# A change to a kernel

A Trainium2 kernel in raw Bass. Each change is traced through the code before it is run; then its result is given, and at the end why.

## The inputs

From the reference program:

~~~python
kernel_name = 'mk_xattn_ffn_d2_seqx_r4_f005d8'
~~~

The reference program's inputs, by name, type and shape:

~~~text
x: float32 [4, 512, 512]
ctx_1024: float32 [4, 512, 256]
L0_xattn_Wq: float32 [512, 2048]
L0_xattn_Wk: float32 [256, 2048]
L0_xattn_Wv: float32 [256, 2048]
L0_xattn_Wo: float32 [2048, 512]
L0_xattn_gq: float32 [128]
L0_xattn_gk: float32 [128]
L0_ffn_SU_ug: float32 [512]
L0_ffn_SU_dp: float32 [2048]
L0_ffn_Wscale_ug: float32 [4096]
L0_ffn_Wscale_dp: float32 [512]
L0_ffn_W_up: float32 [2048, 512]
L0_ffn_W_gate: float32 [2048, 512]
L0_ffn_W_down: float32 [512, 2048]
L1_xattn_in_proj_w: float32 [512, 256]
L1_xattn_conv_w: float32 [512, 4]
L1_xattn_conv_b: float32 [512]
L1_xattn_x_proj_w: float32 [48, 512]
L1_xattn_dt_proj_w: float32 [512, 16]
L1_xattn_dt_proj_b: float32 [512]
L1_xattn_A_log: float32 [512, 16]
L1_xattn_D: float32 [512]
L1_ffn_Wr: float32 [16, 512]
L1_ffn_bias: float32 [16]
L1_ffn_Wg: float32 [16, 512, 256]
L1_ffn_Wu: float32 [16, 512, 256]
L1_ffn_Wd: float32 [16, 256, 512]
L1_ffn_sWg: float32 [512, 256]
L1_ffn_sWu: float32 [512, 256]
L1_ffn_sWd: float32 [256, 512]
~~~

## The kernel

This version passes the check below. Parts that the changes do not touch are left out, as marked.

~~~python
from contextlib import ExitStack
import concourse.bass as bass
from concourse import mybir
F32 = mybir.dt.float32
F32R = mybir.dt.float32r
ALU = mybir.AluOpType
ACT = mybir.ActivationFunctionType
AX_X = mybir.AxisListType.X
P = 128
B = 4
S = 512
TB = S // P
DIM = 512
KD = DIM // P
CD = 256
KC = CD // P
# ... lines 17 to 19 left out
    def __init__(self, eng, sem, base=0):
        self.eng, self.sem, self.base, self.n = eng, sem, base, 0
# ... lines 22 to 39 left out
    def sb(self, name, shape, dt=F32):
        return self.stack.enter_context(self.nc.sbuf_tensor(f"{self.stage}_{name}", shape, dt))
# ... lines 42 to 46 left out
    def ps(self, name, shape, dt=F32):
        return self.stack.enter_context(self.nc.psum_tensor(f"{self.stage}_{name}", shape, dt))
    def sem(self, name):
        self.sems.append(self.nc.alloc_semaphore(f"{self.stage}_{name}"))
        return self.sems[-1]
# ... lines 52 to 56 left out
def split_product(pe, out, lhs, rhs, start, stop):
    (lh, ll), (rh, rl) = lhs, rhs
    pe.matmul(out, lh, rh, start=start, stop=False)
    pe.matmul(out, lh, rl, start=False, stop=False)
    return pe.matmul(out, ll, rh, start=False, stop=stop)
# ... lines 62 to 72 left out
def stage_norm(nc, stage, xs, xT, ident, x=None, ctx=None, ctxT=None, rowsout=None):
    with Scope(nc, stage) as m:
        ident_sb = m.sb("ident", [P, P])
        normed = [m.sb(f"normed{i}", [P, TB, DIM]) for i in range(2)]
# ... lines 77 to 85 left out
        s_ident = m.sem("ident_in")
        s_x = [m.sem(f"x_in{b}") for b in range(B)]
        s_dve = m.sem("dve_steps")
        s_normed, s_tr, s_hi, s_lo = m.sem("normed"), m.sem("transposed"), m.sem("hi"), m.sem("lo")
# ... lines 90 to 195 left out
def stage_attention(nc, xs, xT, ctxT, Wq, Wk, Wv, Wo, gq, gk, W_gate, W_up, guT, ident):
    D = P
# ... lines 198 to 202 left out
    scale = D ** -0.5
# ... lines 204 to 210 left out
    with Scope(nc, "att") as m:
        ident_sb = m.sb("ident", [P, P])
# ... lines 213 to 281 left out
        with m.block() as block:
# ... lines 283 to 480 left out
            def _(act):
# ... lines 482 to 484 left out
                def q_parts(j, h):
                    bank = ps_w[(2, 0)[h]]
                    act.wait_ge(s_q, 2 * j + h + 1)
                    act.copy(qT[:, 0, h, :], bank[:, :]).then_inc(s_qhi, 1)
                    act.activation(qsq[:, h, :], bank[:, :], ACT.Square).then_inc(s_qsq, 1)
                def kt_hi(j, h):
                    act.wait_ge(s_kt, 2 * j + h + 1)
                    act.activation(kT[:, 0, h, :], ps_w[1 + h][:, :], ACT.Copy, scale=gain[:, 0:1]).then_inc(s_kthi, 1)
                def v_hi(j, half):
                    act.wait_ge(s_v, 2 * j + half + 1)
                    act.copy(v[:, 0, 2 * half:2 * half + 2, :], ps_w[half][:, :]).then_inc(s_vhi, 1)
                def exp(i, n):
                    act.wait_ge(s_max, 8 * i + n + 1)
                    act.activation(probs[:, n, :], ps_s[n % 2][:, :], ACT.Exp, bias=bias[:, n:n + 1],
                                   scale=rq[:, n:n + 1], accum_out=sums[:, n:n + 1]).then_inc(s_exp, 1)
                def pt_hi(i, b, h, k):
                    n = (TB + 1) * h + k
                    act.wait_ge(s_pt, TURNS * i + n + 1)
                    act.copy(pT[:, 0, k, :], ps_pt[(b + n) % 2][:, :, :]).then_inc(s_pthi, 1)
                def ffn_hi(hp, i, b):
                    act.wait_ge(s_pt, TURNS * i + TB + 1)
                    act.wait_ge(s_fst, 16 * (i + 1))
                    act.copy(fT[:, 0, :, :], ps_pt[(b + TB) % 2][:, :, :]).then_inc(s_fhi, 1)
                def o_hi(i, h):
                    act.wait_ge(s_pv, 2 * i + h + 1)
                    act.copy(oT[:, 0, h, :], ps_o[:, :]).then_inc(s_ohi, 1)
# ... lines 511 to 617 left out
            def _(dve):
                def split_w(own, hp, cols):
                    dve.wait_ge(s_raw, 48 * (hp + 1))
                    own.after(dve.tensor_copy(w[:, 0, cols], raw[:, cols]))
                    dve.tensor_tensor(w[:, 1, cols], raw[:, cols], w[:, 0, cols].bitcast(F32),
# ... lines 623 to 645 left out
                def scale_k(j):
                    dve.wait_ge(s_rk, j + 1)
                    for n in range(TB * HP):
                        t, h = divmod(n, HP)
# ... lines 650 to 659 left out
                def v_lo(j, half):
                    dve.wait_ge(s_vhi, 2 * j + half + 1)
                    rows = slice(2 * half, 2 * half + 2)
                    dve.tensor_tensor(v[:, 1, rows, :], ps_w[half][:, :].rearrange("p (a n) -> p a n", a=2),
# ... lines 664 to 693 left out
                dve.scalar_tensor_tensor(gain[:, :], gains[:, 0:1], scale, gains[:, 1:2], ALU.mult,
# ... lines 695 to 778 left out
STATES = 16
RANK = 16
ET = DIM // P
def stage_prep(nc, xs, uT0, hs, wdT, W_down, Wscale_dp, SU, ctxT, in_proj, conv_w, conv_b, x_proj, dt_proj, dt_bias,
               u_d, delta_d, du_d, bc_d, ident, had):
    INTER = W_down.shape[1]
    NB = INTER // P
    AG = NB // KD
    DN = KD * AG
    LEVELS = NB.bit_length() - 1
    assert LEVELS % 2 == 0
# ... lines 790 to 796 stand in the diff
        had_r = m.sb("had", [P, P], F32R)
# ... lines 798 to 804 stand in the diff
        dt_raw = m.sb("dt_raw", [P, ET, RANK])
        inT = m.sb("inT", [P, 2, KC, DIM], F32R)
        xT = m.sb("xT", [P, ET, NX])
        dtT = m.sb("dtT", [RANK, DIM])
# ... lines 809 to 811 left out
        cx = [m.sb(f"cx{i}", [P, 2, KC, S], F32R) for i in range(2)]
        conv = [m.sb(f"conv{i}", [P, S]) for i in range(CONVS)]
        us = [m.sb(f"u{i}", [P, ET, S]) for i in range(US)]
        dbl = m.sb("dbl", [NX, S])
        mag = m.sb("mag", [P, ET, S])
        soft = m.sb("soft", [P, ET, S])
        relu = [m.sb(f"relu{i}", [P, ET, S]) for i in range(2)]
        du = m.sb("du", [P, ET, S])
# ... lines 820 to 823 left out
        newton = m.sb("newton", [P, TB])
        rstd = m.sb("rstd", [P, TB])
# ... lines 826 to 837 stand in the diff
        s_dr, s_dout, s_bf = m.sem("down_rotated"), m.sem("down_out"), m.sem("butterflies")
        s_wst = m.sem("down_stored")
        s_t, s_te, s_tl = m.sem("turned"), m.sem("turned_out"), m.sem("turned_lo")
        s_cx = [m.sem(f"cx_in{i}") for i in range(2)]
        s_x, s_conv, s_u, s_dve = m.sem("x"), m.sem("conv"), m.sem("u"), m.sem("dve_steps")
        s_d, s_dbl = m.sem("dbl_made"), m.sem("dbl_copied")
        s_z, s_mag, s_relu = m.sem("z"), m.sem("mag_done"), m.sem("relu_done")
        s_ex, s_soft, s_delta, s_du = m.sem("exp_done"), m.sem("ln_done"), m.sem("delta_done"), m.sem("du_done")
        s_st = [m.sem(f"stored_{n}") for n in ("bc", "delta", "du")]
        s_ust = [m.sem(f"stored_u{i}") for i in range(US)]
        s_rs, s_nrm, s_tr, s_nT = m.sem("rstd_done"), m.sem("normed"), m.sem("transposed"), m.sem("transposed_out")
        s_rot, s_rhi, s_rlo = m.sem("rotated"), m.sem("rotated_hi"), m.sem("rotated_lo")
        with m.block() as block:
# ... lines 851 to 857 stand in the diff
                    sp.dma_start(cx[b % 2][:, :, :, :].bitcast(F32), ctxT[b]).then_inc(s_cx[b % 2], 16)
                def store_u(b):
                    sp.wait_ge(s_u, ET * (b + 1))
                    sp.dma_start(u_d[b], us[b % US][:, :, :]).then_inc(s_ust[b % US], 16)
                def store_bc(b):
                    sp.wait_ge(s_dbl, b + 1)
                    sp.dma_start(bc_d[b], dbl[RANK:NX, :]).then_inc(s_st[0], 16)
                def store_delta(b):
                    sp.wait_ge(s_delta, b + 1)
                    sp.dma_start(delta_d[b], relu[b % 2][:, :, :]).then_inc(s_st[1], 16)
                    sp.wait_ge(s_du, b + 1)
                    sp.dma_start(du_d[b], du[:, :, :]).then_inc(s_st[2], 16)
                def store_last_delta(t):
                    sp.wait_ge(s_delta, B + t)
                    sp.dma_start(delta_d[B - 1, :, t, :], relu[(B - 1) % 2][:, t, :]).then_inc(s_st[1], 16)
                    sp.wait_ge(s_du, B + t)
                    sp.dma_start(du_d[B - 1, :, t, :], du[:, t, :]).then_inc(s_st[2], 16)
# ... lines 875 to 914 stand in the diff
                for q in s_st[1:]:
                    sp.wait_ge(q, 16 * (B - 1 + ET))
                for i in range(US):
                    sp.wait_ge(s_ust[i], 16 * len(range(i, B, US)))
                sp.wait_ge(s_wst, 16 * KD)
            @block.tensor
            def _(pe):
                def turn_down(n):
# ... lines 923 to 974 stand in the diff
                def step_size(b, t):
                    n = b * ET + t
                    if t == 0:
# ... lines 978 to 1035 stand in the diff
                    if t == 0:
                        act.wait_ge(s_rs, 1)
                    if t >= 2:
                        act.wait_ge(s_tr, t - 1)
                    act.activation(normed[t % 2], xs[:, t, :], ACT.Identity, bias=shift[:, t:t + 1],
                                   scale=rstd[:, t:t + 1]).then_inc(s_nrm, 1)
# ... lines 1042 to 1060 stand in the diff
                    if b >= US and t == 0:
                        act.wait_ge(s_ust[b % US], 16 * (b // US))
                        act.wait_ge(s_du, b - US + 1)
                    act.activation(us[b % US][:, t, :], conv[n % CONVS][:, :], ACT.Silu, bias=cb[:, t:t + 1]).then_inc(s_u, 1)
                def low_rank(b):
                    act.wait_ge(s_d, b + 1)
                    if b:
                        act.wait_ge(s_st[0], 16 * b)
                        act.wait_ge(s_z, ET * b)
                    act.copy(dbl[:, :], ps_d[0:NX, :]).then_inc(s_dbl, 1)
                def parts(b, t):
                    n = b * ET + t
                    act.wait_ge(s_z, n + 1)
                    if b and t == 0:
                        act.wait_ge(s_soft, b)
                    act.activation(mag[:, t, :], ps_z[n % 2][:, :], ACT.Abs, bias=db[:, t:t + 1]).then_inc(s_mag, 1)
                    if b >= 2 and t == 0:
                        act.wait_ge(s_st[1], 16 * (b - 1))
                        act.wait_ge(s_du, b - 1)
                    act.activation(relu[b % 2][:, t, :], ps_z[n % 2][:, :], ACT.Relu, bias=db[:, t:t + 1]).then_inc(s_relu, 1)
                def decline(b):
                    act.wait_ge(s_mag, ET * (b + 1))
                    act.activation(mag[:, :, :], mag[:, :, :], ACT.Exp, scale=-1.0).then_inc(s_ex, 1)
                def softplus(b):
                    act.wait_ge(s_ex, b + 1)
                    if b:
                        act.wait_ge(s_delta, b)
                    if b < B - 1:
                        act.activation(soft[:, :, :], mag[:, :, :], ACT.Ln, bias=1.0).then_inc(s_soft, 1)
# ... lines 1090 to 1144 stand in the diff
                        for two, op in ((0, ALU.add), (1, ALU.subtract)):
                            pool.tensor_tensor(d_v[:, :, two, :], s_v[:, :, 0, :], s_v[:, :, 1, :], op).then_inc(s_bf, 1)
            @block.vector
            def _(dve):
                own = Steps(dve, s_dve)
                def spread():
# ... lines 1151 to 1156 left out
                    own.after(dve.tensor_scalar(var_eps[:, :], meanvar[:, :, 1], LN_EPS, None, ALU.add))
                    newton_rsqrt(dve, own, rstd[:, :], var_eps[:, :], guess[:, :], newton[:, :])
                    dve.scalar_tensor_tensor(shift[:, :], meanvar[:, :, 0], -1.0, rstd[:, :], ALU.mult,
# ... lines 1160 to 1166 stand in the diff
                        dve.tensor_scalar(hs[:, 0, k, :], had_f[:, :], su[:, k:k + 1], None, ALU.mult).then_inc(s_hs, 1)
# ... lines 1168 to 1188 stand in the diff
                        ins = dve.scalar_tensor_tensor(c[:, j:S], x[:, 0:S - j], taps[:, t, i:i + 1], c[:, j:S], ALU.mult, ALU.add)
                        if j < TAPS - 1:
                            own.after(ins)
# ... lines 1192 to 1240 stand in the diff
    BLOCKS = INTER // P
    ALL = B * BLOCKS
    CHUNK = 4
    UNITS = BLOCKS * ET
    GU, ROWS, RING, BANKS = 3, 3, 4, 2
    DELTAS, DUS = 6, 8
    LAG = CHUNK - 1
    SC = DIM ** -0.5
    assert BLOCKS == STATES
    def unit(q):
        p, k = divmod(q, UNITS)
# ... lines 1252 to 1256 left out
    with Scope(nc, "mix") as m:
        ident_sb = m.sb("ident", [P, P])
# ... lines 1259 to 1271 left out
        work = [m.sb(f"work{i}", [P, DIM]) for i in range(2)]
        normT = m.sb("normT", [P, KD, S])
        uT = [uT0, m.sb("uT1", [P, 2, KD, S], F32R)]
        gu = [m.sb(f"gu{i}", [P, 2, 2, KD, P], F32R) for i in range(GU)]
        wd = [m.sb(f"wd{i}", [P, CHUNK, DIM]) for i in range(2)]
        sil = [m.sb(f"sil{i}", [P, S]) for i in range(2)]
        hT = [m.sb(f"hT{i}", [P, CHUNK, S]) for i in range(2)]
        delta = [m.sb(f"delta{i}", [P, S]) for i in range(DELTAS)]
        du = [m.sb(f"du{i}", [P, S]) for i in range(DUS)]
# ... lines 1281 to 1283 left out
        ps_g = [m.ps(f"gate{i}", [P, S]) for i in range(2)]
        ps_u = m.ps("up", [P, S])
        ps_y = m.ps("down", [P, DIM])
        state = [m.ps(f"state{i}", [P, S]) for i in range(BANKS)]
        spare = [m.ps(f"spare{i}", [P, DIM]) for i in range(2)]
# ... lines 1289 to 1302 left out
        s_nrm, s_tr, s_nT = m.sem("normed"), m.sem("transposed"), m.sem("transposed_out")
        s_rot, s_rhi, s_rlo = m.sem("rotated"), m.sem("rotated_hi"), m.sem("rotated_lo")
        s_skip, s_yd = m.sem("skipped"), m.sem("skip_added")
        s_z, s_gat, s_gt, s_res = m.sem("z_done"), m.sem("gated"), m.sem("gated_turned"), m.sem("res_done")
        with m.block() as block:
            @block.sync
            def _(sp):
# ... lines 1310 to 1317 left out
                def load_rows(g):
                    b, n = divmod(g, STATES)
                    if g >= ROWS:
                        sp.wait_ge(s_term, (g - ROWS + 1) * ET)
                    for j in range(2):
                        src = bc_d[b, j * STATES + n:j * STATES + n + 1, :]
# ... lines 1324 to 1326 left out
                def load_delta(i):
                    if i >= DELTAS:
                        sp.wait_ge(s_decay, last_unit(i - DELTAS) + 1)
                    sp.dma_start(delta[i % DELTAS][:, :], delta_d[i // ET, :, i % ET, :]).then_inc(s_delta[i % DELTAS], 16)
                def load_du(i):
                    if i >= DUS:
                        sp.wait_ge(s_drive, last_unit(i - DUS) + 1)
                    sp.dma_start(du[i % DUS][:, :], du_d[i // ET, :, i % ET, :]).then_inc(s_du[i % DUS], 16)
# ... lines 1335 to 1348 left out
                sp.dma_start(wsc[:, :], Wscale_ug.rearrange("(n p) -> p n", p=P), allow_slow_non_contiguous=True).then_inc(s_const, 16)
                sp.dma_start(sud[:, :], SU_dp.rearrange("(n p) -> p n", p=P), allow_slow_non_contiguous=True).then_inc(s_const, 16)
# ... lines 1351 to 1353 left out
                sp.dma_start(ident_sb[:, :], ident).then_inc(s_const, 16)
                sp.dma_start(d[:, :], skip.rearrange("(t p) -> p t", p=P), allow_slow_non_contiguous=True).then_inc(s_const, 16)
# ... lines 1356 to 1361 left out
                for s in range(ALL):
                    b, j = divmod(s, BLOCKS)
# ... lines 1364 to 1386 left out
            def _(pe):
                def gate(n):
                    b, j = divmod(n, BLOCKS)
                    w, x = gu[n % GU], uT[b % 2]
                    pe.wait_ge(s_gu[n % GU], 16 * (n // GU + 1))
                    if j == 0 and b:
                        pe.wait_ge(s_rlo, KD * b)
                    if n >= 2:
                        pe.wait_ge(s_silu, n - 1)
                    for k in range(KD):
                        mm = split_product(pe, ps_g[n % 2][:, :], (w[:, 0, 0, k, :], w[:, 0, 1, k, :]),
                                           (x[:, 0, k, :], x[:, 1, k, :]), k == 0, k == KD - 1)
                    mm.then_inc(s_gate, 1)
                def up(n):
# ... lines 1401 to 1403 left out
                    for k in range(KD):
                        mm = split_product(pe, ps_u[:, :], (w[:, 1, 0, k, :], w[:, 1, 1, k, :]),
                                           (x[:, 0, k, :], x[:, 1, k, :]), k == 0, k == KD - 1)
                    mm.then_inc(s_up, 1)
                def down(n):
                    c, t = divmod(n, TB)
# ... lines 1410 to 1415 left out
                    for k in range(CHUNK):
                        mm = pe.matmul(ps_y[:, :], hT[c % 2][:, k, tok], wd[c % 2][:, k, :], start=(k == 0), stop=(k == CHUNK - 1))
                    mm.then_inc(s_y, 1)
                def turn(b, t):
                    pe.wait_ge(s_nrm, TB * (b - 1) + t + 1)
                    if t >= 2:
                        pe.wait_ge(s_nT, TB * (b - 1) + t - 1)
                    elif b >= 2:
                        pe.wait_ge(s_rlo, KD * (b - 1))
                        if b >= 3:
                            pe.wait_ge(s_res, TB * (b - 2))
                    for k in range(KD):
                        tr = pe.transpose(spare[t % 2][:, k * P:(k + 1) * P], work[t % 2][:, k * P:(k + 1) * P], ident_sb[:, :])
                    tr.then_inc(s_tr, 1)
                def rotate(b, o):
                    if o < 2:
                        pe.wait_ge(s_nT, TB * b)
                    else:
                        pe.wait_ge(s_rlo, KD * (b - 1) + o - 1)
                    for k in range(KD):
                        g = 0 if hadamard_sign(k, o) > 0 else 1
                        mm = pe.matmul(spare[o % 2][:, :], hs[:, g, k, :], normT[:, k, :], start=(k == 0), stop=(k == KD - 1))
                    mm.then_inc(s_rot, 1)
                def turn_gated(b, t):
                    if t == 0:
                        pe.wait_ge(s_gat, ET * (b + 1))
                    if t < 2:
                        if b + 2 < B:
                            pe.wait_ge(s_rlo, KD * (b + 2))
                        elif b:
# ... lines 1446 to 1448 left out
                    for e in range(ET):
                        tr = pe.transpose(spare[t % 2][:, e * P:(e + 1) * P], y[b % 2][e][:, t * P:(t + 1) * P], ident_sb[:, :])
                    tr.then_inc(s_gt, 1)
# ... lines 1452 to 1456 left out
                for s in range(ALL):
                    b, j = divmod(s, BLOCKS)
# ... lines 1459 to 1463 left out
                    if b + 1 < B:
                        if j == 4:
                            turn(b + 1, 0)
                            turn(b + 1, 1)
                        if j == 5:
                            turn(b + 1, 2)
# ... lines 1470 to 1490 left out
            def _(act):
                def decay(q):
# ... lines 1493 to 1502 left out
                    act.activation(state[q % BANKS][:, :], delta[i % DELTAS][:, :], ACT.Exp,
                                   scale=a[:, t, n:n + 1]).then_inc(s_decay, 1)
                def silu(n):
# ... lines 1506 to 1509 left out
                    act.activation(sil[n % 2][:, :], ps_g[n % 2][:, :], ACT.Silu, scale=wsc[:, at:at + 1]).then_inc(s_silu, 1)
                def norm(b, t):
                    if t == 0:
                        act.wait_ge(s_rs, b)
                    if t >= 2:
                        act.wait_ge(s_tr, TB * (b - 1) + t - 1)
                    elif b >= 2:
                        act.wait_ge(s_yd, ET * (b - 2) + t + 3)
                    act.activation(work[t % 2][:, :], xs[:, b * TB + t, :], ACT.Identity, bias=shift[:, t:t + 1],
                                   scale=rstd[:, t:t + 1]).then_inc(s_nrm, 1)
                def turned(b, t):
# ... lines 1521 to 1523 left out
                    act.copy(normT[:, :, t * P:(t + 1) * P],
                             spare[t % 2][:, :].rearrange("p (k n) -> p k n", k=KD)).then_inc(s_nT, 1)
                def rotated(b, o):
                    act.wait_ge(s_rot, KD * (b - 1) + o + 1)
                    if b >= 2:
                        act.wait_ge(s_up, BLOCKS * (b - 1))
                    act.activation(uT[b % 2][:, 0, o, :], spare[o % 2][:, :], ACT.Copy, scale=SC).then_inc(s_rhi, 1)
                def z(b, t):
# ... lines 1532 to 1540 left out
                    act.activation(work[t % 2][:, :], xs[:, b * TB + t, :], ACT.Silu, bias=shift[:, c:c + 1],
                                   scale=rstd[:, c:c + 1]).then_inc(s_z, 1)
# ... lines 1543 to 1703 left out
                def rotated_lo(b, o):
                    dve.wait_ge(s_rhi, KD * (b - 1) + o + 1)
                    dve.scalar_tensor_tensor(uT[b % 2][:, 1, o, :], spare[o % 2][:, :], SC,
                                             uT[b % 2][:, 0, o, :].bitcast(F32), ALU.mult, ALU.subtract).then_inc(s_rlo, 1)
# ... lines 1708 to 1775 left out
def stage_shared_router(nc, xs, x, xT, gate_w, up_w, down_w, Wr, bias, ident, iota, before, token, plan):
    N = B * TB
# ... lines 1778 to 1786 left out
        ident_sb = m.sb("ident", [P, P])
        iota_sb = m.sb("iota", [P, P])
        before_sb = m.sb("before", [P, P])
# ... lines 1790 to 1826 left out
        pair = m.ps("pair", [P, 2, N, EXPERTS])
# ... lines 1828 to 1830 left out
        ps_t = bank[:, 0:KD * EXPERTS].rearrange("p (k e) -> p k e", k=KD)
        ps_l = bank[:, 0:N * EXPERTS].rearrange("p (n e) -> p n e", n=N)
        ps_s = bank[:, 0:EVEN]
        ps_c, ps_r = pair[:, 0, :, :], pair[:, 1, :, :]
        s_in = m.sem("in")
        s_t, s_whi, s_wlo, s_l = m.sem("turned"), m.sem("w_hi"), m.sem("w_lo"), m.sem("logits_done")
        s_st = m.sem("stored")
# ... lines 1838 to 2070 left out
        ident_sb = m.sb("ident", [P, P])
# ... lines 2072 to 2076 left out
        xT = [m.sb(f"xT{i}", [P, 2, KD, P], F32R) for i in range(2)]
# ... lines 2078 to 2080 left out
        ps_x = [m.ps(f"x{i}", [P, KD, P]) for i in range(2)]
# ... lines 2082 to 2096 left out
        s_st = m.sem("stored")
# ... lines 2098 to 2271 left out
        s_first, s_sum, s_st = m.sem("first_added"), m.sem("summed"), m.sem("stored")
# ... lines 2273 to 2310 left out
    normT = scratch("normT", (B, P, 2, KD, S))
# ... lines 2312 to 2314 left out
    u_d, delta_d, du_d = (scratch(n, (B, P, ET, S)) for n in ("u_d", "delta_d", "du_d"))
    bc_d = scratch("bc_d", (B, 2 * STATES, S))
# ... lines 2317 to 2326 left out
            uT0 = f.sb("uT0", [P, 2, KD, S], F32R)
            hs = f.sb("hs", [P, 2, KD, P])
# ... lines 2329 to 2365 left out
~~~

## The check

Each version is built for the chip and then run in the instruction-level simulator with its race detector on. The run must end, and the outputs must be finite and agree with the reference within bounds. A version can fail by a data race, a semaphore race, a deadlock, NaN or inf, wrong values, a read of memory that it has not written, or a refusal by the build. The simulator fills memory that was never written with NaN and refuses most reads of bytes that still belong to an earlier tile.

## Change 1, to the kernel above

~~~diff
--- before.py
+++ after.py
@@ -790,7 +790,7 @@
     NX = RANK + 2 * STATES
     TAPS = conv_w.shape[1]
     SC = DIM ** -0.5
-    CONVS, US = 4, 3
+    CONVS, US, WR = 4, 3, 3
     with Scope(nc, "prep") as m:
         ident_sb = m.sb("ident", [P, P])
         had_f = m.sb("had_f", [P, P])
@@ -798,7 +798,7 @@
         su = m.sb("su", [P, KD])
         dscale = m.sb("dscale", [P, KD])
         dsc = m.sb("dsc", [P, KD])
-        wraw = [m.sb(f"wraw{k}", [P, INTER]) for k in range(KD)]
+        wraw = [m.sb(f"wraw{k}", [P, INTER]) for k in range(WR)]
         dT = m.sb("dT", [P, 2, 2, DIM], F32R)
         half = m.sb("half", [P, INTER])
         x_raw = m.sb("x_raw", [NX, DIM])
@@ -826,12 +826,12 @@
         shift = m.sb("shift", [P, TB])
         in_raw = relu[0][:, :, 0:CD]
         normed = [relu[1][:, i, :] for i in range(2)]
-        normT = soft
-        ps_x = [m.ps(f"x{i}", [P, S]) for i in range(3)]
+        normT = m.sb("normT", [P, KD, S])
+        ps_x = [m.ps(f"x{i}", [P, S]) for i in range(2)]
         ps_d = m.ps("dbl_ps", [P, S])
         ps_z = [m.ps(f"z{i}", [P, S]) for i in range(2)]
-        turned = [m.ps(f"turned{i}", [P, DIM]) for i in range(2)]
-        s_dsin, s_ident, s_hin, s_su, s_in = (m.sem(f"{n}_in") for n in ("dscale", "ident", "had", "su", "weights"))
+        ps_t, ps_r, ps_n = m.ps("down_turned", [P, DIM]), m.ps("down_rotated", [P, DIM]), m.ps("first_turned", [P, DIM])
+        s_dsin, s_ident, s_hin, s_su, s_in, s_iin = (m.sem(f"{n}_in") for n in ("dscale", "ident", "had", "su", "weights", "in_proj"))
         s_had, s_hs, s_dsc = m.sem("had_rounded"), m.sem("had_signed"), m.sem("dscale_done")
         s_wraw = [m.sem(f"wraw_in{k}") for k in range(KD)]
         s_ws, s_dt, s_dhi, s_dlo = m.sem("w_scaled"), m.sem("down_turned"), m.sem("down_hi"), m.sem("down_lo")
@@ -851,7 +851,9 @@
             @block.sync
             def _(sp):
                 def load_down(k):
-                    sp.dma_start(wraw[k][:, :], W_down[k * P:(k + 1) * P, :]).then_inc(s_wraw[k], 16)
+                    if k >= WR:
+                        sp.wait_ge(s_wst, 16 * (k - WR + 1))
+                    sp.dma_start(wraw[k % WR][:, :], W_down[k * P:(k + 1) * P, :]).then_inc(s_wraw[k], 16)
                 def load_ctx(b):
                     if b >= 2:
                         sp.wait_ge(s_x, ET * (b - 1))
@@ -875,40 +877,40 @@
                 def store_down(k):
                     sp.wait_ge(s_bf, 2 * LEVELS * (k + 1))
                     sp.dma_start(wdT[:, :, k * P:(k + 1) * P],
-                                 wraw[k][:, :].rearrange("p (a n) -> p a n", n=P)).then_inc(s_wst, 16)
-                load_down(0)
-                sp.dma_start(dscale[:, :], Wscale_dp.rearrange("(k p) -> p k", p=P), allow_slow_non_contiguous=True).then_inc(s_dsin, 16)
+                                 wraw[k % WR][:, :].rearrange("p (a n) -> p a n", n=P)).then_inc(s_wst, 16)
+                sp.dma_start(in_raw, in_proj.rearrange("(t p) d -> p t d", p=P)).then_inc(s_iin, 16)
+                sp.dma_start(ident_sb[:, :], ident).then_inc(s_ident, 16)
                 sp.dma_start(had_f[:, :], had).then_inc(s_hin, 16)
                 sp.dma_start(su[:, :], SU.rearrange("(k p) -> p k", p=P), allow_slow_non_contiguous=True).then_inc(s_su, 16)
-                sp.dma_start(ident_sb[:, :], ident).then_inc(s_ident, 16)
-                load_down(1)
-                sp.dma_start(in_raw, in_proj.rearrange("(t p) d -> p t d", p=P)).then_inc(s_in, 16)
-                load_down(2)
+                sp.dma_start(dscale[:, :], Wscale_dp.rearrange("(k p) -> p k", p=P), allow_slow_non_contiguous=True).then_inc(s_dsin, 16)
+                load_down(0)
                 sp.dma_start(x_raw[:, :], x_proj).then_inc(s_in, 16)
                 sp.dma_start(dt_raw[:, :, :], dt_proj.rearrange("(t p) r -> p t r", p=P)).then_inc(s_in, 16)
+                load_ctx(0)
                 sp.dma_start(taps[:, :, :], conv_w.rearrange("(t p) r -> p t r", p=P)).then_inc(s_in, 16)
                 sp.dma_start(cb[:, :], conv_b.rearrange("(t p) -> p t", p=P), allow_slow_non_contiguous=True).then_inc(s_in, 16)
                 sp.dma_start(db[:, :], dt_bias.rearrange("(t p) -> p t", p=P), allow_slow_non_contiguous=True).then_inc(s_in, 16)
-                load_down(3)
-                load_ctx(0)
+                load_down(1)
                 load_ctx(1)
+                load_down(2)
                 load_ctx(2)
                 store_u(0)
                 store_down(0)
                 store_bc(0)
                 load_ctx(3)
+                load_down(3)
                 store_u(1)
+                store_down(1)
                 store_bc(1)
-                store_down(1)
                 store_delta(0)
                 store_u(2)
+                store_bc(2)
                 store_down(2)
-                store_bc(2)
                 store_delta(1)
                 store_u(3)
-                store_down(3)
                 store_bc(3)
                 store_delta(2)
+                store_down(3)
                 for t in range(ET):
                     store_last_delta(t)
                 sp.wait_ge(s_st[0], 16 * B)
@@ -923,52 +925,69 @@
                     k, g = divmod(n, AG)
                     if g == 0:
                         pe.wait_ge(s_ws, k + 1)
-                    if n >= 2:
-                        pe.wait_ge(s_dlo, n - 1)
+                    if n:
+                        pe.wait_ge(s_dlo, n)
                     for i in range(KD):
                         a = g * KD + i
-                        tr = pe.transpose(turned[n % 2][:, i * P:(i + 1) * P], wraw[k][:, a * P:(a + 1) * P], ident_sb[:, :])
+                        tr = pe.transpose(ps_t[:, i * P:(i + 1) * P], wraw[k % WR][:, a * P:(a + 1) * P], ident_sb[:, :])
                     tr.then_inc(s_dt, 1)
                 def rotate_down(n):
                     pe.wait_ge(s_dlo, n + 1)
-                    if n >= 2:
-                        pe.wait_ge(s_dout, n - 1)
-                    pe.matmul(ps_z[n % 2][:, :], had_r[:, :], dT[:, n % 2, 0, :], start=True, stop=False)
-                    pe.matmul(ps_z[n % 2][:, :], had_r[:, :], dT[:, n % 2, 1, :], start=False, stop=True).then_inc(s_dr, 1)
+                    if n:
+                        pe.wait_ge(s_dout, n)
+                    pe.matmul(ps_r[:, :], had_r[:, :], dT[:, n % 2, 0, :], start=True, stop=False)
+                    pe.matmul(ps_r[:, :], had_r[:, :], dT[:, n % 2, 1, :], start=False, stop=True).then_inc(s_dr, 1)
                 def turn(t):
                     pe.wait_ge(s_nrm, t + 1)
-                    if t >= 2:
-                        pe.wait_ge(s_nT, t - 1)
+                    if t:
+                        pe.wait_ge(s_nT, t)
                     for k in range(KD):
-                        tr = pe.transpose(ps_x[t % 2][:, k * P:(k + 1) * P], normed[t % 2][:, k * P:(k + 1) * P], ident_sb[:, :])
+                        tr = pe.transpose(ps_n[:, k * P:(k + 1) * P], normed[t % 2][:, k * P:(k + 1) * P], ident_sb[:, :])
                     tr.then_inc(s_tr, 1)
                 def rotate(o):
                     if o == 0:
                         pe.wait_ge(s_hs, 2 * KD)
                         pe.wait_ge(s_nT, TB)
-                    if o == KD - 1:
-                        pe.wait_ge(s_rlo, 1)
+                    else:
+                        pe.wait_ge(s_rlo, o)
                     for k in range(KD):
                         g = 0 if hadamard_sign(k, o) > 0 else 1
-                        mm = pe.matmul(ps_x[o % 3][:, :], hs[:, g, k, :], normT[:, k, :], start=(k == 0), stop=(k == KD - 1))
+                        mm = pe.matmul(ps_n[:, :], hs[:, g, k, :], normT[:, k, :], start=(k == 0), stop=(k == KD - 1))
                     mm.then_inc(s_rot, 1)
+                def turn_input(k):
+                    if k:
+                        pe.wait_ge(s_tl, k)
+                    for t in range(ET):
+                        tr = pe.transpose(ps_d[:, t * P:(t + 1) * P], in_raw[:, t, k * P:(k + 1) * P], ident_sb[:, :])
+                    tr.then_inc(s_t, 1)
+                def turn_rank():
+                    pe.wait_ge(s_in, 16 * 5)
+                    pe.wait_ge(s_tl, KC)
+                    for t in range(ET):
+                        tr = pe.transpose(ps_d[:, t * NX:(t + 1) * NX], x_raw[:, t * P:(t + 1) * P], ident_sb[0:NX, 0:NX])
+                    tr.then_inc(s_t, 1)
+                def turn_dt():
+                    pe.wait_ge(s_te, KC + 1)
+                    for t in range(ET):
+                        tr = pe.transpose(ps_d[0:RANK, t * P:(t + 1) * P], dt_raw[:, t, :], ident_sb[:, :])
+                    tr.then_inc(s_t, 1)
                 def channels(n):
                     b, t = divmod(n, ET)
                     if t == 0:
                         pe.wait_ge(s_cx[b % 2], 16 * (b // 2 + 1))
-                    if n >= 3:
-                        pe.wait_ge(s_conv, n - 2)
-                    elif n == 0:
-                        pe.wait_ge(s_rlo, KD)
+                    if n >= 2:
+                        pe.wait_ge(s_conv, n - 1)
                     cols = slice(t * P, (t + 1) * P)
                     for k in range(KC):
-                        mm = split_product(pe, ps_x[n % 3][:, :], (inT[:, 0, k, cols], inT[:, 1, k, cols]),
+                        mm = split_product(pe, ps_x[n % 2][:, :], (inT[:, 0, k, cols], inT[:, 1, k, cols]),
                                            (cx[b % 2][:, 0, k, :], cx[b % 2][:, 1, k, :]), k == 0, k == KC - 1)
                     mm.then_inc(s_x, 1)
                 def low_rank(b):
                     pe.wait_ge(s_u, ET * (b + 1))
                     if b:
                         pe.wait_ge(s_dbl, b)
+                    else:
+                        pe.wait_ge(s_te, KC + 2)
                     for t in range(ET):
                         mm = pe.matmul(ps_d[0:NX, :], xT[:, t, :], us[b % US][:, t, :], start=(t == 0), stop=(t == ET - 1))
                     mm.then_inc(s_d, 1)
@@ -978,58 +997,47 @@
                         pe.wait_ge(s_dbl, b + 1)
                     if n >= 2:
                         pe.wait_ge(s_relu, n - 1)
-                    else:
-                        pe.wait_ge(s_dout, DN)
                     pe.matmul(ps_z[n % 2][:, :], dtT[:, t * P:(t + 1) * P], dbl[0:RANK, :], start=True,
                               stop=True).then_inc(s_z, 1)
                 pe.wait_ge(s_ident, 16)
-                for t in range(TB):
-                    turn(t)
+                pe.wait_ge(s_iin, 16)
+                turn_input(0)
+                turn(0)
+                turn_input(1)
+                turn(1)
+                turn(2)
                 turn_down(0)
+                turn_rank()
+                turn(3)
+                turn_dt()
+                pe.wait_ge(s_had, 1)
+                rotate_down(0)
                 turn_down(1)
-                pe.wait_ge(s_had, 1)
-                for n in range(DN):
-                    rotate_down(n)
-                    if n + 2 < DN:
-                        turn_down(n + 2)
-                    if n in (1, 4, 7, 10):
-                        rotate((n - 1) // 3)
-                    if n == 5:
-                        pe.wait_ge(s_in, 16 * 6)
-                        for t in range(ET):
-                            tr = pe.transpose(ps_d[:, t * P:(t + 1) * P], in_raw[:, t, 0:P], ident_sb[:, :])
-                        tr.then_inc(s_t, 1)
-                    if n == 8:
-                        pe.wait_ge(s_tl, 1)
-                        for t in range(ET):
-                            tr = pe.transpose(ps_d[:, t * P:(t + 1) * P], in_raw[:, t, P:2 * P], ident_sb[:, :])
-                        tr.then_inc(s_t, 1)
-                    if n == 11:
-                        pe.wait_ge(s_tl, KC)
-                        for t in range(ET):
-                            tr = pe.transpose(ps_d[:, t * NX:(t + 1) * NX], x_raw[:, t * P:(t + 1) * P], ident_sb[0:NX, 0:NX])
-                        tr.then_inc(s_t, 1)
-                    if n == 13:
-                        pe.wait_ge(s_te, KC + 1)
-                        for t in range(ET):
-                            tr = pe.transpose(ps_d[0:RANK, t * P:(t + 1) * P], dt_raw[:, t, :], ident_sb[:, :])
-                        tr.then_inc(s_t, 1)
-                    if n >= DN - 3:
-                        channels(n - (DN - 3))
-                pe.wait_ge(s_te, KC + 2)
-                for n in range(3, 6):
-                    channels(n)
-                for b in range(B):
-                    for n in range(ET * b + 6, ET * b + 10):
-                        if n < B * ET:
-                            channels(n)
-                        if n == ET * b + 6:
+                pe.wait_ge(s_tl, KC)
+                channels(0)
+                channels(1)
+                rotate_down(1)
+                turn_down(2)
+                for s in range((B + 1) * ET):
+                    b, t = divmod(s - ET, ET)
+                    if b >= 0:
+                        if t == 0:
                             low_rank(b)
-                        if n == ET * b + 7:
+                            if b:
+                                rotate(b - 1)
+                        if t == 1:
                             step_size(b, 0)
+                        if t == 2:
                             step_size(b, 1)
-                    step_size(b, 2)
-                    step_size(b, 3)
+                            step_size(b, 2)
+                        if t == 3:
+                            step_size(b, 3)
+                    if s + 2 < DN:
+                        channels(s + 2)
+                        rotate_down(s + 2)
+                    if s + 3 < DN:
+                        turn_down(s + 3)
+                rotate(KD - 1)
             @block.scalar
             def _(act):
                 def norm(t):
@@ -1042,19 +1050,19 @@
                 def norm_out(t):
                     act.wait_ge(s_tr, t + 1)
                     act.copy(normT[:, :, t * P:(t + 1) * P],
-                             ps_x[t % 2][:, :].rearrange("p (k n) -> p k n", k=KD)).then_inc(s_nT, 1)
+                             ps_n[:, :].rearrange("p (k n) -> p k n", k=KD)).then_inc(s_nT, 1)
                 def rotated(o):
                     act.wait_ge(s_rot, o + 1)
-                    act.activation(uT0[:, 0, o, :], ps_x[o % 3][:, :], ACT.Copy, scale=SC).then_inc(s_rhi, 1)
+                    act.activation(uT0[:, 0, o, :], ps_n[:, :], ACT.Copy, scale=SC).then_inc(s_rhi, 1)
                 def down_hi(n):
                     act.wait_ge(s_dt, n + 1)
                     if n >= 2:
                         act.wait_ge(s_dr, n - 1)
-                    act.copy(dT[:, n % 2, 0, :], turned[n % 2][:, :]).then_inc(s_dhi, 1)
+                    act.copy(dT[:, n % 2, 0, :], ps_t[:, :]).then_inc(s_dhi, 1)
                 def down_out(n):
                     k, g = divmod(n, AG)
                     act.wait_ge(s_dr, n + 1)
-                    act.copy(wraw[k][:, g * DIM:(g + 1) * DIM], ps_z[n % 2][:, :]).then_inc(s_dout, 1)
+                    act.copy(wraw[k % WR][:, g * DIM:(g + 1) * DIM], ps_r[:, :]).then_inc(s_dout, 1)
                 def u(b, t):
                     n = b * ET + t
                     act.wait_ge(s_conv, n + 1)
@@ -1090,55 +1098,60 @@
                     else:
                         for t in range(ET):
                             act.activation(soft[:, t, :], mag[:, t, :], ACT.Ln, bias=1.0).then_inc(s_soft, 1)
-                for t in range(TB + 1):
-                    if t < TB:
-                        norm(t)
-                    if t:
-                        norm_out(t - 1)
+                def input_hi(k):
+                    act.wait_ge(s_t, k + 1)
+                    act.copy(inT[:, 0, k, :], ps_d[:, :]).then_inc(s_te, 1)
+                norm(0)
+                norm(1)
+                input_hi(0)
+                norm_out(0)
+                norm_out(1)
+                input_hi(1)
+                norm(2)
+                norm_out(2)
                 down_hi(0)
+                act.wait_ge(s_t, KC + 1)
+                act.copy(xT[:, :, :], ps_d[:, 0:ET * NX].rearrange("p (t n) -> p t n", t=ET)).then_inc(s_te, 1)
+                norm(3)
+                act.wait_ge(s_t, KC + 2)
+                act.copy(dtT[:, :], ps_d[0:RANK, :]).then_inc(s_te, 1)
+                down_out(0)
                 down_hi(1)
-                for n in range(DN):
-                    down_out(n)
-                    if n + 2 < DN:
-                        down_hi(n + 2)
-                    if n in (2, 5, 8, 11):
-                        rotated((n - 2) // 3)
-                    if n == 6:
-                        act.wait_ge(s_t, 1)
-                        act.copy(inT[:, 0, 0, :], ps_d[:, :]).then_inc(s_te, 1)
-                    if n == 9:
-                        act.wait_ge(s_t, 2)
-                        act.copy(inT[:, 0, 1, :], ps_d[:, :]).then_inc(s_te, 1)
-                    if n == 11:
-                        act.wait_ge(s_t, KC + 1)
-                        act.copy(xT[:, :, :], ps_d[:, 0:ET * NX].rearrange("p (t n) -> p t n", t=ET)).then_inc(s_te, 1)
-                    if n == 13:
-                        act.wait_ge(s_t, KC + 2)
-                        act.copy(dtT[:, :], ps_d[0:RANK, :]).then_inc(s_te, 1)
-                for b in range(B):
-                    u(b, 0)
-                    u(b, 1)
-                    if b:
-                        for t in range(ET):
-                            parts(b - 1, t)
-                    u(b, 2)
-                    u(b, 3)
-                    if b:
-                        decline(b - 1)
-                    low_rank(b)
-                    if b:
-                        softplus(b - 1)
-                for t in range(ET):
-                    parts(B - 1, t)
-                decline(B - 1)
-                softplus(B - 1)
+                norm_out(3)
+                down_out(1)
+                down_hi(2)
+                for s in range((B + 1) * ET):
+                    b, t = divmod(s - ET, ET)
+                    if b >= 0:
+                        if t == 0:
+                            low_rank(b)
+                            if b:
+                                rotated(b - 1)
+                        if t == 1:
+                            parts(b, 0)
+                        if t == 2:
+                            parts(b, 1)
+                            parts(b, 2)
+                        if t == 3:
+                            parts(b, 3)
+                    if s < B * ET:
+                        u(s // ET, s % ET)
+                    if s + 2 < DN:
+                        down_out(s + 2)
+                    if s + 3 < DN:
+                        down_hi(s + 3)
+                    if b >= 0 and t == 3:
+                        decline(b)
+                        if b == B - 1:
+                            rotated(KD - 1)
+                        softplus(b)
             @block.gpsimd
             def _(pool):
                 for k in range(KD):
                     pool.wait_ge(s_dout, AG * (k + 1))
                     for level in range(LEVELS):
                         width = P << level
-                        pair = (wraw[k], half) if level % 2 == 0 else (half, wraw[k])
+                        pair = (wraw[k % WR], half) if level % 2 == 0 else (half, wraw[k % WR])
                         s_v, d_v = (x[:, :].rearrange("p (g two w) -> p g two w", two=2, w=width) for x in pair)
                         if k + level:
                             pool.wait_ge(s_bf, 2 * (LEVELS * k + level))
@@ -1160,7 +1173,7 @@
                                              ALU.mult).then_inc(s_rs, 1)
                 def scale_down(k):
                     dve.wait_ge(s_wraw[k], 16)
-                    dve.tensor_scalar(wraw[k][:, :], wraw[k][:, :], dsc[:, k:k + 1], None, ALU.mult).then_inc(s_ws, 1)
+                    dve.tensor_scalar(wraw[k % WR][:, :], wraw[k % WR][:, :], dsc[:, k:k + 1], None, ALU.mult).then_inc(s_ws, 1)
                 def signed_hadamard():
                     dve.wait_ge(s_su, 16)
                     for k in range(KD):
@@ -1168,21 +1181,23 @@
                         dve.tensor_scalar(hs[:, 1, k, :], had_f[:, :], su[:, k:k + 1], -1.0, ALU.mult, ALU.mult).then_inc(s_hs, 1)
                 def down_lo(n):
                     dve.wait_ge(s_dhi, n + 1)
-                    dve.tensor_tensor(dT[:, n % 2, 1, :], turned[n % 2][:, :], dT[:, n % 2, 0, :].bitcast(F32),
+                    dve.tensor_tensor(dT[:, n % 2, 1, :], ps_t[:, :], dT[:, n % 2, 0, :].bitcast(F32),
                                       ALU.subtract).then_inc(s_dlo, 1)
                 def rotated_lo(o):
                     dve.wait_ge(s_rhi, o + 1)
-                    dve.scalar_tensor_tensor(uT0[:, 1, o, :], ps_x[o % 3][:, :], SC, uT0[:, 0, o, :].bitcast(F32),
+                    dve.scalar_tensor_tensor(uT0[:, 1, o, :], ps_n[:, :], SC, uT0[:, 0, o, :].bitcast(F32),
                                              ALU.mult, ALU.subtract).then_inc(s_rlo, 1)
                 def input_lo(k):
                     dve.wait_ge(s_te, k + 1)
                     dve.tensor_tensor(inT[:, 1, k, :], ps_d[:, :], inT[:, 0, k, :].bitcast(F32), ALU.subtract).then_inc(s_tl, 1)
                 def convolve(b, t):
                     n = b * ET + t
+                    if n == 0:
+                        dve.wait_ge(s_in, 16 * 5)
                     dve.wait_ge(s_x, n + 1)
                     if n >= CONVS:
                         dve.wait_ge(s_u, n - CONVS + 1)
-                    c, x = conv[n % CONVS], ps_x[n % 3]
+                    c, x = conv[n % CONVS], ps_x[n % 2]
                     own.after(dve.tensor_scalar(c[:, :], x[:, :], taps[:, t, TAPS - 1:TAPS], None, ALU.mult))
                     for j in range(1, TAPS):
                         i = TAPS - 1 - j
@@ -1192,49 +1207,48 @@
                     ins.then_inc(s_conv, 1)
                 def step_sizes(b):
                     delta = relu[b % 2]
-                    if b:
-                        dve.wait_ge(s_st[2], 16 * b)
                     if b < B - 1:
                         dve.wait_ge(s_soft, b + 1)
                         dve.tensor_tensor(delta[:, :, :], delta[:, :, :], soft[:, :, :], ALU.add).then_inc(s_delta, 1)
                         dve.wait_ge(s_delta, b + 1)
+                        if b:
+                            dve.wait_ge(s_st[2], 16 * b)
                         dve.tensor_tensor(du[:, :, :], delta[:, :, :], us[b % US][:, :, :], ALU.mult).then_inc(s_du, 1)
                     else:
                         for t in range(ET):
                             dve.wait_ge(s_soft, b + t + 1)
                             dve.tensor_tensor(delta[:, t, :], delta[:, t, :], soft[:, t, :], ALU.add).then_inc(s_delta, 1)
                             dve.wait_ge(s_delta, b + t + 1)
+                            if t == 0:
+                                dve.wait_ge(s_st[2], 16 * b)
                             dve.tensor_tensor(du[:, t, :], delta[:, t, :], us[b % US][:, t, :], ALU.mult).then_inc(s_du, 1)
                 spread()
+                dve.wait_ge(s_hin, 16)
+                dve.tensor_copy(had_r[:, :], had_f[:, :]).then_inc(s_had, 1)
+                signed_hadamard()
                 dve.wait_ge(s_dsin, 16)
                 dve.tensor_scalar(dsc[:, :], dscale[:, :], INTER ** -0.5, None, ALU.mult).then_inc(s_dsc, 1)
                 dve.wait_ge(s_dsc, 1)
+                input_lo(0)
                 scale_down(0)
-                dve.wait_ge(s_hin, 16)
-                dve.tensor_copy(had_r[:, :], had_f[:, :]).then_inc(s_had, 1)
-                signed_hadamard()
-                for n in range(DN):
-                    down_lo(n)
-                    if n == 0:
-                        scale_down(1)
-                    if n == 3:
-                        scale_down(2)
-                    if n == 6:
-                        scale_down(3)
-                    if n in (2, 5, 8, 11):
-                        rotated_lo((n - 2) // 3)
-                    if n == 7:
-                        input_lo(0)
-                    if n == 10:
-                        input_lo(1)
+                input_lo(1)
+                down_lo(0)
+                down_lo(1)
                 for s in range(B * ET):
-                    convolve(s // ET, s % ET)
-                    if s == 9:
-                        step_sizes(0)
-                    if s == 13:
-                        step_sizes(1)
+                    b, t = divmod(s, ET)
+                    convolve(b, t)
+                    if s + 2 < DN:
+                        down_lo(s + 2)
+                    if (s + 3) % AG == 0 and (s + 3) // AG < KD:
+                        scale_down((s + 3) // AG)
+                    if b >= 2 and t == 1:
+                        rotated_lo(b - 2)
+                    if b >= 2 and t == ET - 1:
+                        step_sizes(b - 2)
                 step_sizes(B - 2)
+                rotated_lo(2)
                 step_sizes(B - 1)
+                rotated_lo(KD - 1)
 EXPERTS = 16
 def stage_mix(nc, xs, uT0, hs, guT, wdT, Wscale_ug, SU_dp, A_log, skip, u_d, delta_d, du_d, bc_d, ident):
     INTER = SU_dp.shape[0]
~~~

### Trace

1. Hunks in order.
- `WR` = 3: `wraw` has 3 buffers instead of 4, indexed `k % WR`.
- `normT` gets its own SBUF instead of aliasing `soft`.
- PSUM becomes `ps_x` x2, `ps_d`, `ps_z` x2, `ps_t`, `ps_r`, `ps_n`. Semaphore `s_iin` is new.
- SP: `load_down(3)` waits on `s_wst`; loads and stores are reordered.
- PE: single-bank waits, `turn_input`/`turn_rank`/`turn_dt`, a new 20-trip loop.
- ACT: a matching prologue and loop. Pool: `k % WR`.
- DVE: `s_in` wait in `convolve`, the `s_st[2]` wait moved in `step_sizes`, a new order.

2. Sizes. `assert BLOCKS == STATES` gives INTER = 2048, so NB = 16, AG = 4, DN = 16, LEVELS = 4. One `wraw` less frees 8192 bytes per partition; `normT` adds 4*512*4 = 8192. Net zero. PSUM was 3+1+2+2 = 8 banks and is now 2+1+2+3 = 8, each [P, 512] fp32, which matches the 8 banks of the Trainium skill's page "PSUM — Partial Sum Buffer".

3. Input counts. `s_in` now covers x_raw, dt_raw, taps, cb, db: five DMAs, 80. `turn_rank` and `convolve` at n = 0 wait for 80. Does ACT read `cb` early? `u(0,0)` waits `s_conv` ≥ 1, behind that DVE wait. `db` in `parts` comes behind `s_z`. PE waits `s_iin` 16 before it reads `in_raw`.

4. `ps_d` in the prologue. turn_input(0) raises s_t to 1, input_hi(0) s_te to 1, input_lo(0) s_tl to 1; turn_input(1) waits s_tl 1. turn_rank waits s_tl 2, the xT copy raises s_te to 3, turn_dt waits 3, the dtT copy makes 4, `low_rank(0)` waits `KC + 2` = 4. Every reader is closed before the next writer.

5. Prologue progress. ACT norm_out(1) needs turn(1), which follows turn_input(1), which needs input_lo(0); DVE reaches that after the setup loads, and ACT's input_hi(0) is earlier. norm(3) waits s_tr 2 and follows the xT copy, whose turn_rank precedes turn(3). turn_dt precedes rotate_down(0), whose s_dlo 1 comes from down_lo(0). ACT then runs down_out(0) and down_hi(1), and turn_down(1) needs only s_dlo 1. No cycle.

6. Down pipeline. `turn_down(n)` waits s_dlo n, covering the ACT and DVE reads of `ps_t`, since down_lo waits s_dhi. `rotate_down(n)` waits s_dout n for `ps_r`. `down_hi(n)` waits s_dr n-1 for dT slot n % 2. Trip s = 0: channels(2) needs s_conv 1, rotate_down(2) needs s_dlo 3 and s_dout 2, turn_down(3) needs s_dlo 3; DVE trip 0 gives convolve(0) and down_lo(2), whose down_hi(2) is in the ACT prologue. Trip 13: channels(15) and rotate_down(15) have the same distances, with turn_down stopping at 15 on trip 12.

7. Is `wraw[0]` reloaded too early? `load_down(3)` waits `s_wst` ≥ 16. SP issues only store_down(0) before it, so no other store can meet that count. store_down(0) waits s_bf 8, the end of Pool's k = 0; LEVELS is even, so the result is back in `wraw[0]`. Pool had waited s_dout 4, behind all PE, ACT and DVE accesses of block 0.

8. Can that reload deadlock? SP must pass s_x 4, s_u 4, s_bf 8, s_dbl 1 (ACT trip 4), s_x 8 (PE trip 5), s_wst 16. `(s + 3) % AG` puts scale_down(1), (2), (3) at DVE trips 1, 5, 9. turn_down(12) is at PE trip 9, so block 3 is wanted after all those values exist. Before turn_down(4), scale_down(1) follows down_lo(3), whose down_hi(3) is at ACT trip 0. No circular wait. ctx 2 is wanted at PE trip 6 and needs s_x 4; ctx 3 at trip 10 needs nothing later than trip 5.

9. Main loop, z side. low_rank(b) at trip 4b+4 needs s_u 4(b+1) from ACT trip 4b+3. Step sizes at trips 5, 6, 6, 7: n = 2 needs s_relu 1 (ACT trip 5), n = 3 needs 2 (trip 6). ACT's low_rank(3) at trip 16 needs store_bc(2), for which SP passes store_delta(0), fed by DVE trip 11. `u(3,0)` at trip 12 needs s_du 1, also DVE trip 11, and store_u(0).

10. Softplus against step_sizes. softplus(1), ACT trip 11, waits s_delta 1; step_sizes(0) at DVE trip 11 needs s_soft 1 from ACT trip 7, and down_lo(13) before it needs ACT trip 10. softplus(2) at trip 15 waits s_delta 2; step_sizes(1) needs s_soft 2 from trip 11. The last `rotated(3)` needs rotate(3), which needs s_rlo 3, after step_sizes(2), which needs s_soft 3 from trip 15. Only then softplus(3). It ends.

11. `ps_n` late. turn(3) is emptied by norm_out(3), and rotate(0) at trip 8 waits s_nT 4. rotate(1) waits s_rlo 1 (DVE trip 9), rotate(2) waits 2 (trip 13), rotate(3) waits 3. `normT` must survive until then, and no longer being `soft`, it does. `normed` in `relu[1]` is read last by turn(3), behind norm_out(3), before parts(1,0); `in_raw` is finished likewise before parts(0,0).

12. Moved wait. The `du` write still follows s_st[2] 16*b, and t = 0 of the last batch waits 48, the three earlier du stores. The add writes `relu[b % 2]`, guarded in `parts` by s_st[1] and s_du. But does `s_delta` now let store_delta(b) start while the previous delta store is pending, so that the wait s_st[1] ≥ 16*(b-1) mixes two stores? The page "DMA: Bandwidth & Descriptors" warns that two DMAs in flight on one semaphore can do this. Before the change the s_st[2] wait named only the du store's completion, never the delta store's directly, so s_st[1] had no direct completion edge there either. The printed change removes no wait on s_st[1], though the window widens. This stays a residual risk of kind C.

13. Remaining. `ps_x[n % 2]` is reused after s_conv n-1. s_st[1] and s_st[2] end at 16*7 = 112, from three whole stores plus four quarters; s_wst ends at 64. The final step_sizes read `us` slots not rewritten.

14. Forecast: counts and order close on every engine. The riskiest new access, the reload of `wraw[0]`, is closed by `sp.wait_ge(s_wst, 16 * (k - WR + 1))`. The doubt left is the shared s_st[1]. A pass is expected.

Verdict before the run: it passes the check (chance of passing: 82 in 100).

### Result

The version failed with a semaphore race.

~~~text
SemaphoreRace: SP (I-6137) increments semaphore 140:prep_stored_delta from 16 to 32 and is not ordered after Activation (I-6742)'s wait for it >= 16, which can be met by SP (I-6127) (incremented it to 16) and also by this update: on hardware the wait may pass after either.
~~~

## Trying a fix

Step 12's risk is this fault: semaphore 140 is `s_st[1]`. SP I-6137 is `store_delta(1)`, raising it 16 to 32; I-6127 is `store_delta(0)`; the Activation wait is `parts(2, 0)`. Each delta store must follow its predecessor's completion; waiting in SP keeps the moved DVE wait.

~~~diff
--- before.py
+++ after.py
@@ -867,4 +867,6 @@
                 def store_delta(b):
                     sp.wait_ge(s_delta, b + 1)
+                    if b:
+                        sp.wait_ge(s_st[1], 16 * b)
                     sp.dma_start(delta_d[b], relu[b % 2][:, :, :]).then_inc(s_st[1], 16)
                     sp.wait_ge(s_du, b + 1)
~~~

`store_delta(1)` now follows 16 and `store_delta(2)` follows 32, so neither can mix with the counts that `parts(2, 0)` and `parts(3, 0)` wait for. The quarter stores come later in SP order. The new wait needs only a transfer SP already issued, so it adds no cycle, and totals stay 112. The remaining risk is a second fault elsewhere in the large reordering that the first report hid; a pass is likely. Chance of passing: 88 in 100.

The patched version passed the check.

The run confirms that ordering each whole delta store after its predecessor satisfies the check; the patched version was not run on a chip. The patch cures the fault and gives up the overlap of those stores, with SP held meanwhile. "Each delta store must follow its predecessor's completion" is too strong: following ACT's wait would do, and the quarter stores need not follow one another. Moving the DVE wait back before the add, untested here, is another place.

## Why change 1 failed

The deciding rule is that an increment outside a wait's count which could meet the wait in place of one counted is safe only when it is ordered after the wait or after the increments counted. In the passing kernel `dve.wait_ge(s_st[2], 16 * b)` stood before the add that raises `s_delta`. So delta store 1 was issued after du store 0 had completed, and SP issues du store 0 after delta store 0.

By the Trainium skill's page "DMA: Bandwidth & Descriptors", each engine's semaphore write lands only after all its earlier writes. The checker likely takes du store 0's completion as covering both. Change 1 moved the wait behind `s_delta` and lost that cover.

A chip could be harmed too: ACT may overwrite `relu[0]` while an engine still reads it for store 0.

The trace in hindsight. Step 12 reached the place and left it as "a residual risk of kind C". It said the old `s_st[2]` wait "named only the du store's completion, never the delta store's directly", and so gave it no weight.

Both stores have 128 partitions outermost, likely 16 engines each, so a full du count also covers the earlier delta store.

The question to ask was what else the moved wait held back. The diff shows it: `.then_inc(s_delta, 1)` now comes before the wait, and `store_delta(1)` needs only `s_delta` ≥ 2. The SP waits between stores 0 and 1 (`s_du`, `s_u`, `s_dbl`, `s_bf`) do not imply that delta store 0 has completed. The patched version states that completion in SP itself.

Step 12's "removes no wait on s_st[1]" is true but beside the point. Step 14's "counts and order close on every engine" is false: the order of the delta stores against the count that `parts(2, 0)` waits for did not close.

To carry over. When a wait on a DMA's completion moves past a semaphore increment, list the later DMAs that this increment releases. For each one that shares a semaphore with an earlier DMA, find the waits whose count leaves the later DMA out. Check that the later DMA is issued after each such wait has passed, or after the DMAs which that wait counts have completed. Where no such wait exists, the shared semaphore needs no such order.
